# A change to a kernel

A Trainium2 kernel in raw Bass. Each change is traced through the code before it is run; then its result is given, and at the end why.

## The inputs

The reference program's inputs, by name, type and shape:

~~~text
L0_attn_x: float32 [2, 2048, 128]
L0_attn_Wdt: float32 [128, 128]
L0_attn_bdt: float32 [128]
L0_attn_WB: float32 [16, 128]
L0_attn_WC: float32 [16, 128]
L0_attn_A_log: float32 [128, 16]
L0_attn_Dp: float32 [128]
L0_ffn_router_w: float32 [64, 128]
L0_ffn_correction_bias: float32 [64]
L0_ffn_up_w: float32 [64, 128, 64]
L0_ffn_down_w: float32 [64, 64, 128]
L0_ffn_shared_up_w: float32 [128, 256]
L0_ffn_shared_down_w: float32 [256, 128]
~~~

## The kernel

This version passes the check below. Parts that the changes do not touch are left out, as marked.

~~~python
from contextlib import ExitStack
import numpy as np
import concourse.bass as bass
from concourse import mybir
F32 = mybir.dt.float32
F32R = mybir.dt.float32r
BF16 = mybir.dt.bfloat16
I32 = mybir.dt.int32
ALU = mybir.AluOpType
ACT = mybir.ActivationFunctionType
AX = mybir.AxisListType
P = 128
LOG1P = [0.999999970540657, -0.49999501516787703, 0.33319271342517287, -0.24844369892616386,
# ... lines 14 to 18 left out
def layer_program(nc, x_in, wdt_in, bdt_in, wb_in, wc_in, alog_in, dp_in, rw_in, cbias_in,
                  up_in, down_in, sup_in, sdown_in, out):
    BATCH, SEQ, D = x_in.shape
    N = wb_in.shape[0]
    E, _, I = up_in.shape
    SH = sup_in.shape[1]
    T = BATCH * SEQ
    CT = 512
    NCH = T // CT
    CPB = SEQ // CT
    KB = CT // P
# ... lines 30 to 38 stand in the diff
        return x_flat[bass.ds(c * CT, CT), :].rearrange("(k p) d -> p k d", p=P)
    def out_chunk(c):
        return out_flat[bass.ds(c * CT, CT), :].rearrange("(k p) d -> p k d", p=P)
    def col(v):
        return v.rearrange("(p a) -> p a", a=1)
    with ExitStack() as ctx:
        def sb(name, shape, dt=F32):
            return ctx.enter_context(nc.sbuf_tensor(name, shape, dt))
        def sem(name):
            return ctx.enter_context(nc.semaphore(name))
        up_hi, up_lo = sb("up_hi", [P, E * I], F32R), sb("up_lo", [P, E * I], F32R)
        down = sb("down", [P, PAIRS, D])
        sup_hi, sup_lo = sb("sup_hi", [P, SH], F32R), sb("sup_lo", [P, SH], F32R)
        sdown = sb("sdown", [P, SHP, D])
        proj_hi, proj_lo = sb("proj_hi", [P, 3, P], F32R), sb("proj_lo", [P, 3, P], F32R)
        onehot_e = sb("onehot_e", [P, E, I], F32R)
        onehot_bc = sb("onehot_bc", [P, 2 * N], F32R)
        ident = sb("ident", [P, P])
# ... lines 57 to 59 left out
        keep = sb("keep", [P, NCH])
        cbias = sb("cbias", [P, E])
        before = sb("before", [P, G, G])
        halves = sb("halves", [P, KB])
        dt_all, dtx_all, rest = sb("dt_all", [P, T]), sb("dtx_all", [P, T]), sb("rest", [P, T])
        bc_all = sb("bc_all", [P, T], F32R)
        x_hi, x_lo = sb("x_hi", [P, 2 * CT], F32R), sb("x_lo", [P, 2 * CT], F32R)
        comb = sb("comb", [P, 2 * CT], F32R)
        xs, xn = sb("xs", [P, KB, D]), sb("xn", [P, KB, D])
        stats, mv = sb("stats", [P, KB, 6]), sb("mv", [P, KB, 2])
        vare, rstd = sb("vare", [P, KB]), sb("rstd", [P, KB])
        xt = sb("xt", [P, CT])
# ... lines 72 to 86 stand in the diff
        prod, yacc = sb("prod", [P, 2, CT]), sb("yacc", [P, CT])
        ot, xr, res = sb("ot", [P, CT]), sb("xr", [P, KB, D]), sb("res", [P, KB, D])
        gmax = sb("gmax", [P, NCH])
        gm1, gmt, flag = sb("gm1", [P, 1]), sb("gmt", [1, 1]), sb("flag", [1, 1], I32)
        colb = sb("colb", [P, 2, P], F32R)
        ones = relu[:, 0, 0:P]
        bcs, hs, da = (relu[:, 1, o:o + 2 * w].rearrange("p (b n) -> p b n", b=2)
                       for o, w in ((0, 2 * N), (128, N), (192, N)))
        junk, ss, nrm, scl = sb("junk", [P, 2, N]), sb("ss", [P, 2]), sb("nrm", [P, 2]), sb("scl", [P, 2])
        up_raw = rest
# ... lines 97 to 102 left out
        oh64 = dtx_all[:, P:P + E]
        smallt = dtx_all[:, 512:512 + 3 * P]
        def bank(name):
            return ctx.enter_context(nc.psum_tensor(name, [P, CT], F32))
        U = [bank("U0"), bank("U1")]
        CB = bank("CB")
        DN = bank("DN")
# ... lines 110 to 119 stand in the diff
        xt_done, xhi_ready, xlo_ready = sem("xt_done"), sem("xhi_ready"), sem("xlo_ready")
        z_done, z_copied, wexp_ready, sp_ready, th_ready, dt_ready, dtx_ready = (
            sem("z_done"), sem("z_copied"), sem("wexp_ready"), sem("sp_ready"), sem("th_ready"),
            sem("dt_ready"), sem("dtx_ready"))
        bc_done, bchi_ready, bclo_ready = sem("bc_done"), sem("bchi_ready"), sem("bclo_ready")
        lg_done, lg_copied, lgt_done, sig_exp = sem("lg_done"), sem("lg_copied"), sem("lgt_done"), sem("sig_exp")
        cc_ready, ct_done, chi_ready, clo_ready = sem("cc_ready"), sem("ct_done"), sem("chi_ready"), sem("clo_ready")
        up_done, relu_done, sq_done, cb_done, mul_done, down_done = (
            sem("up_done"), sem("relu_done"), sem("sq_done"), sem("cb_done"), sem("mul_done"), sem("down_done"))
        tanh_done, exp_done, bb_done, bcc_done, db_done, scan_done = (
            sem("tanh_done"), sem("exp_done"), sem("bb_done"), sem("bcc_done"), sem("db_done"), sem("scan_done"))
        ym_done, yacc_done, carry_done, gram_done = (
            sem("ym_done"), sem("yacc_done"), sem("carry_done"), sem("gram_done"))
# ... lines 133 to 138 stand in the diff
            sem("s_col"), sem("s_bc"), sem("s_exp"), sem("s_ss"), sem("s_norm"),
            sem("s_sqrt"), sem("s_ot"), sem("s_otd"), sem("s_res"), sem("s_store"), sem("s_xr"))
        def wait(eng, s, value):
            if not isinstance(value, int) or value > 0:
                eng.wait_ge(s, value)
        def alone(eng):
            eng.sem_inc(passed, 1)
        def sl(c):
# ... lines 147 to 155 stand in the diff
            def then(self, ins):
                ins.then_inc(self.s, 1)
                self.n += 1
            def wait(self, by_itself=False):
                wait(self.eng, self.s, self.base + self.n)
                if by_itself:
                    alone(self.eng)
        block = ctx.enter_context(nc.Block())
        @block.sync
        def _(sp):
            for r in range(P // (2 * N)):
                sp.dma_start(small[2 * N * r:2 * N * r + N, 1, :], wb_in).then_inc(w_small, 16)
                sp.dma_start(small[2 * N * r + N:2 * N * (r + 1), 1, :], wc_in).then_inc(w_small, 16)
            sp.dma_start(small[:, 0, :], wdt_in).then_inc(w_small, 16)
            for r in range(P // E):
                sp.dma_start(small[E * r:E * (r + 1), 2, :], rw_in).then_inc(w_small, 16)
            sp.dma_start(xs[:, :, :], x_chunk(0)).then_inc(x_loaded, 16)
            sp.dma_start(alog, alog_in).then_inc(w_late, 16)
            sp.dma_start(bdt[:, :], col(bdt_in)).then_inc(w_late, 16)
# ... lines 175 to 186 stand in the diff
                    alone(sp)
                    sp.dma_start(xs[:, :, :], x_chunk(c + 1)).then_inc(x_loaded, 16)
                if not first:
                    sp.dma_start(xr[:, :, :], x_chunk(c - 1)).then_inc(xr_loaded, 16)
                    wait(sp, res_ready, c)
                    alone(sp)
                    sp.dma_start(out_chunk(c - 1), res[:, :, :]).then_inc(stored, 16)
                    sp.wait_ge(stored, 16 * c)
                    alone(sp)
            transfers(0, True, False)
            with sp.Fori(1, NCH - 1) as c:
                transfers(c, False, False)
            transfers(NCH - 1, False, True)
            transfers(NCH, False, True)
            sp.wait_ge(flag_ready, 1)
            safe = sp.value_load(flag[0:1, 0:1])
            with sp.If(safe == 0):
                with sp.Fori(0, NCH) as c:
                    sp.dma_start(xr[:, :, :], x_chunk(c)).then_inc(s_xr, 16)
                    sp.wait_ge(s_res, c + 1)
                    alone(sp)
                    sp.dma_start(out_chunk(c), res[:, :, :]).then_inc(s_store, 16)
                    sp.wait_ge(s_store, 16 * (c + 1))
                    alone(sp)
        @block.gpsimd
        def _(pool):
# ... lines 213 to 226 left out
            init(g.affine_select(out=before[:, :, :], in_=before[:, :, :], compare_op=ALU.is_gt, fill=0.0,
                                 base=0, pattern=[[1, G], [-1, G]], channel_multiplier=0))
# ... lines 229 to 234 left out
            def prep(pc, slot):
                chain = chains["p"]
                if slot == 2:
                    pool.wait_ge(var_ready, pc + 1)
                    alone(pool)
# ... lines 240 to 273 stand in the diff
                    pool.wait_ge(scan_done, c * N + n + 1)
                    alone(pool)
                    nxt = NCH - 1 if isinstance(c, int) and c == NCH - 1 else c + 1
                    g.tensor_tensor(carry[:, n:n + 1], h[:, n % 2, CT - 1:CT], keep[:, bass.ds(nxt, 1)],
                                    ALU.mult).then_inc(carry_done, 1)
                    if n:
                        pool.wait_ge(ym_done, c * N + n + 1)
# ... lines 281 to 290 stand in the diff
                assert last or chains["p"].n == POOL_PREP, chains["p"].n
            chains["p"] = Chain(pool, pool_prep, 0)
            pool.wait_ge(w_late, 5 * 16)
# ... lines 294 to 303 stand in the diff
            act_e.wait_ge(w_late, 5 * 16)
            a.activation(th, alog, ACT.Tanh, scale=0.1).then_inc(act_init, 1)
            act_e.wait_ge(act_init, 1)
            a.activation(ea, th, ACT.Exp, scale=10.0).then_inc(act_init, 1)
            a.activation(sup_hi[:, :], sup_raw, ACT.Copy).then_inc(act_init, 1)
# ... lines 309 to 344 stand in the diff
            def main(c, slot):
                s = c * SLOTS + slot
                n = slot // 2
                act_e.wait_ge(up_done, s + 1)
                wait(act_e, sq_done, s - 1)
                a.activation(relu[:, slot % 2, :], U[slot % 2][:, :], ACT.Relu).then_inc(relu_done, 1)
                if n < N and slot % 2 == 0:
                    wait(act_e, scan_done, c * N + n - 1)
                    alone(act_e)
                    a.activation(decay[:, n % 2, :], dt_all[:, sl(c)], ACT.Tanh, scale=a16[:, n:n + 1]).then_inc(tanh_done, 1)
                if n < N and slot % 2 == 1:
# ... lines 356 to 369 stand in the diff
                    if not last:
# ... lines 371 to 384 stand in the diff
                with act_e.Fori(0, SEQ) as t:
                    for b in range(2):
                        i = a.activation(da[:, b, :], a16[:, :], ACT.Tanh, scale=dt_all[:, bass.ds(t + b * SEQ, 1)])
                    i.then_inc(s_exp, 1)
                    act_e.wait_ge(s_exp, 2 * t + 1)
                    a.activation(da[:, :, :], da[:, :, :], ACT.Exp, scale=16.0).then_inc(s_exp, 1)
                    act_e.wait_ge(s_norm, t + 1)
                    a.activation(nrm[:, :], M[:, 64:66], ACT.Sqrt).then_inc(s_sqrt, 1)
        @block.vector
        def _(dve):
            v = nc.vector
            dve.wait_ge(act_init, 3)
            v.tensor_scalar(a16[:, :], ea, -1.0 / 16, None, ALU.mult).then_inc(dve_init, 1)
            v.memset(dtbias[:, :], -0.5 * DT_MID / DT_HALF).then_inc(dve_init, 1)
# ... lines 399 to 401 left out
            v.tensor_copy(onehot_e[:, :, :], oh64.unsqueeze(2).broadcast_to([P, E, I])).then_inc(dve_init, 1)
            dve.wait_ge(proj_ready, 1)
            v.tensor_tensor(proj_lo[:, :, :].rearrange("p a k -> p (a k)"), M[:, 0:3 * P],
                            proj_hi[:, :, :].rearrange("p a k -> p (a k)").bitcast(F32), ALU.subtract).then_inc(proj_ready, 1)
# ... lines 406 to 415 left out
            def prep(pc, slot):
                ch = chains["v"]
                def op(f, *args, **kw):
                    ch.wait(f in (v.max, v.match_replace))
                    ch.then(f(*args, **kw))
                if slot == 1:
                    dve.wait_ge(x_loaded, 16 * (pc + 1))
                    for k in range(KB):
                        i = v.bn_stats(stats[:, k, :], xs[:, k, :])
                    ch.then(i)
                    ch.wait(True)
                    for k in range(KB):
                        i = v.bn_aggr(mv[:, k, :], stats[:, k, :])
                    i.then_inc(var_ready, 1)
                if slot == 3:
                    dve.wait_ge(rstd_ready, pc + 1)
                    wait(dve, lgt_done, pc)
                    for k in range(KB):
# ... lines 434 to 454 stand in the diff
                    ch.wait()
                    v.tensor_tensor(t2a[:, :, :], t4a[:, :, 0:2], t4a[:, :, 2:4], ALU.max)
# ... lines 457 to 506 stand in the diff
            def mul(c, slot):
                s = c * SLOTS + slot
# ... lines 509 to 544 stand in the diff
                    chains["v"] = Chain(dve, dve_prep, (c + 1) * DVE_PREP)
                for slot in range(SLOTS):
                    n = slot // 2
                    if slot == 0:
                        dve.wait_ge(dtx_ready, c + 1)
                    if slot:
                        if slot <= PAIRS:
# ... lines 552 to 561 stand in the diff
                        v.tensor_tensor(db[:, :], dtx_all[:, sl(c)], BB[:, :], ALU.mult).then_inc(db_done, 1)
                    if slot % 2 == 1 and n < N:
                        dve.wait_ge(db_done, c * N + n + 1)
                        dve.wait_ge(exp_done, c * N + n + 1)
                        wait(dve, gram_done, c * N + n - 1)
                        wait(dve, carry_done, c * N + max(n - 1, 0))
                        initial = 0.0 if first else carry[:, n:n + 1]
                        v.tensor_tensor_scan(h[:, n % 2, :], decay[:, n % 2, :], db[:, :], initial,
                                             ALU.mult, ALU.add).then_inc(scan_done, 1)
                    if not last:
                        prep(c + 1, slot)
                assert last or chains["v"].n == DVE_PREP, chains["v"].n
# ... lines 574 to 586 stand in the diff
            v.tensor_reduce(gm1[:, :], gmax[:, :], axis=AX.X, op=ALU.max).then_inc(g_end, 1)
            dve.wait_ge(g_end, 2)
            v.tensor_reduce(gmt[:, :], GR[0:1, 0:P], axis=AX.X, op=ALU.max).then_inc(g_end, 1)
            dve.wait_ge(g_end, 3)
            v.tensor_scalar(flag[:, :], gmt[:, :], SAFE_SQUARE, None, ALU.is_lt).then_inc(flag_ready, 1)
            dve.wait_ge(flag_ready, 1)
            safe = dve.value_load(flag[0:1, 0:1])
            with dve.If(safe == 0):
# ... lines 595 to 638 left out
                with dve.Fori(0, NCH) as c:
                    v.tensor_tensor(ot[:, :], rest[:, sl(c)], dt_all[:, sl(c)], ALU.add).then_inc(s_ot, 1)
                    dve.wait_ge(s_otd, c + 1)
                    dve.wait_ge(s_xr, 16 * (c + 1))
                    v.tensor_tensor(res[:, :, :], M[:, :].rearrange("p (k d) -> p k d", k=KB), xr[:, :, :],
                                    ALU.add).then_inc(s_res, 1)
        @block.tensor
        def _(pe):
            mm = nc.tensor.matmul
            def three(dst, hi, lo, cols, start=True, stop=True):
                mm(dst, hi, x_hi[:, cols], start=start, stop=False)
                mm(dst, hi, x_lo[:, cols], start=False, stop=False)
                return mm(dst, lo, x_hi[:, cols], start=False, stop=stop)
            def transposes(src):
                for k in range(KB):
                    i = nc.tensor.transpose(M[:, k * P:(k + 1) * P], src(k), ident[:, :])
                return i
            pe.wait_ge(const_ready, 1)
            pe.wait_ge(w_small, 16 * (2 * (P // (2 * N)) + 1 + P // E))
# ... lines 658 to 696 stand in the diff
                    wait(pe, diag_done, c)
                pe.wait_ge(ym_done, c * N + n + 1)
                top = h[:, n % 2, :].bitcast(BF16).rearrange("p (t two) -> p t two", two=2)
                for k in range(KB):
                    hb = top[:, k * P:(k + 1) * P, 1]
                    i = mm(GR[:, k * P:(k + 1) * P], hb, hb, start=n == 0 and k == 0,
                           stop=n == N - 1 and k == KB - 1, skip_group_check=True)
                i.then_inc(gram_done, 1)
            def chunk(c, first, last):
                for slot in range(SLOTS):
                    s = c * SLOTS + slot
# ... lines 708 to 714 stand in the diff
                        three(U[slot % 2][:, :], up_hi[:, w], up_lo[:, w], par(c)).then_inc(up_done, 1)
# ... lines 716 to 727 stand in the diff
                           start=True, stop=True).then_inc(bb_done, 1)
                    if slot % 2 == 1 and n < N:
                        wait(pe, ym_done, c * N + n)
                        mm(BCC[:, :], onehot_bc[:, N + n:N + n + 1].broadcast_to([P, P]), bc_all[:, sl(c)],
# ... lines 732 to 742 stand in the diff
            def out_mm(c):
                pe.wait_ge(ot_ready, c + 1)
                wait(pe, clo_ready, c + 2 if not (isinstance(c, int) and c >= NCH - 2) else NCH)
                transposes(lambda k: ot[:, k * P:(k + 1) * P]).then_inc(ot_done, 1)
# ... lines 747 to 761 stand in the diff
            pe.wait_ge(flag_ready, 1)
            pe.wait_ge(res_ready, NCH)
            safe = pe.value_load(flag[0:1, 0:1])
            with pe.If(safe == 0):
                with pe.Fori(0, SEQ) as t:
                    pe.wait_ge(s_col, t + 1)
                    for b in range(2):
                        i = mm(M[:, 2 * N * b:2 * N * (b + 1)], colb[:, b, :], onehot_bc[:, :], start=True, stop=True)
                    i.then_inc(s_bc, 1)
                    pe.wait_ge(s_ss, t + 1)
                    mm(M[:, 64:66], ones[:, :], ss[:, :], start=True, stop=True).then_inc(s_norm, 1)
                with pe.Fori(0, NCH) as c:
                    pe.wait_ge(s_ot, c + 1)
                    transposes(lambda k: ot[:, k * P:(k + 1) * P]).then_inc(s_otd, 1)
# ... lines 776 to 791 left out
~~~

## The check

Each version is built for the chip and then run in the instruction-level simulator with its race detector on. The run must end, and the outputs must be finite and agree with the reference within bounds. A version can fail by a data race, a semaphore race, a deadlock, NaN or inf, wrong values, a read of memory that it has not written, or a refusal by the build. The simulator fills memory that was never written with NaN and refuses most reads of bytes that still belong to an earlier tile. The race detector takes semaphore waits and drains, with what follows from them, as order. Queue order serves between TensorE's matmuls and transposes, except in the row-tile case below; on another engine it does not order a compute instruction's write after an earlier compute instruction's read, whatever the distance. It also counts as data races, when nothing orders them, two engines on one PSUM bank and 32-partition quadrant, reads included; two matmuls from different row tiles of one tiling mode into one bank and quadrant; and two Pool instructions in which different Q7 cores both read or both write the same 16 partitions, the cores being counted from each operand's start partition. A wait on an engine's compute instruction covers its earlier compute instructions. Most reads of SBUF or PSUM bytes last written under another tensor's name are refused, padding included.

## Change 1, to the kernel above

~~~diff
--- before.py
+++ after.py
@@ -30,9 +30,9 @@
     PAIRS = E // 2
     SHP = SH // P
     SLOTS = PAIRS + SHP
+    QUARTERS = 4
     G, TOPG = 8, 4
     EG = E // G
-    RSTEPS = 11
     x_flat = x_in.rearrange("b l d -> (b l) d")
     out_flat = out.rearrange("b l d -> (b l) d")
     def x_chunk(c):
@@ -72,15 +72,17 @@
         zt, wexp, poly, zpos = sb("zt", [P, CT]), sb("wexp", [P, CT]), sb("poly", [P, CT]), sb("zpos", [P, CT])
         logit = xn[:, :, :].rearrange("p k d -> p (k d)")
         sig, sfc = sb("sig", [P, KB, E]), sb("sfc", [P, KB, E])
-        t4a, t4b = sb("t4a", [P, KB * G, 4]), sb("t4b", [P, KB * G, 4])
+        t4 = sb("t4", [P, 2, KB * G, 4])
+        t4a, t4b = t4[:, 0], t4[:, 1]
         t2a, t2b, t2c = sb("t2a", [P, KB * G, 2]), sb("t2b", [P, KB * G, 2]), sb("t2c", [P, KB * G, 2])
         g1a, g1b, g1c = sb("g1a", [P, KB * G]), sb("g1b", [P, KB * G]), sb("g1c", [P, KB * G])
-        cmp_a, cmp_b = sb("cmp_a", [P, KB * G, G]), sb("cmp_b", [P, KB * G, G])
         top8 = sb("top8", [P, KB, 8])
         masked, picked = sb("masked", [P, KB, E]), sb("picked", [P, KB, E])
+        cmp_a = t4[:, :, :, :].rearrange("p a g e -> p (a g e)").rearrange("p (g h) -> p g h", h=G)
+        cmp_b = picked[:, :, :].rearrange("p k e -> p (k e)").rearrange("p (g h) -> p g h", h=G)
         wsum, wrec = sb("wsum", [P, KB]), sb("wrec", [P, KB])
         cc = sb("cc", [P, KB, 2, E])
-        relu, sq, act = sb("relu", [P, 2, CT]), sb("sq", [P, 2, CT]), sb("act", [P, 2, CT])
+        relu, sq, act = sb("relu", [P, 2, CT]), sb("sq", [P, 2, CT]), sb("act", [P, 3, CT])
         decay, db = sb("decay", [P, 2, CT]), sb("db", [P, CT])
         h = sb("h", [P, 2, CT])
         carry = sb("carry", [P, N])
@@ -110,10 +112,12 @@
         BB, BCC = bank("BB"), bank("BCC")
         GR = bank("GR")
         M = bank("M")
-        w_small, w_up, w_down, w_late = sem("w_small"), sem("w_up"), sem("w_down"), sem("w_late")
+        w_small, w_late, w_sdown = sem("w_small"), sem("w_late"), sem("w_sdown")
+        w_up = [sem(f"w_up{q}") for q in range(QUARTERS)]
+        w_down = [sem(f"w_down{q}") for q in range(QUARTERS)]
         const_ready, pool_init = sem("const_ready"), sem("pool_init")
-        wt_ready, proj_ready, up_split, act_init, dve_init = (
-            sem("wt_ready"), sem("proj_ready"), sem("up_split"), sem("act_init"), sem("dve_init"))
+        wt_ready, proj_ready, up_high, up_split, act_init, dve_init = (
+            sem("wt_ready"), sem("proj_ready"), sem("up_high"), sem("up_split"), sem("act_init"), sem("dve_init"))
         x_loaded, xr_loaded, stored = sem("x_loaded"), sem("xr_loaded"), sem("stored")
         dve_prep, pool_prep, act_prep = sem("dve_prep"), sem("pool_prep"), sem("act_prep")
         var_ready, rstd_ready, xn_ready = sem("var_ready"), sem("rstd_ready"), sem("xn_ready")
@@ -133,6 +137,7 @@
         rest_done, ot_ready, ot_done, res_ready, diag_done, gmax_done = (
             sem("rest_done"), sem("ot_ready"), sem("ot_done"), sem("res_ready"), sem("diag_done"), sem("gmax_done"))
         g_end, flag_ready = sem("g_end"), sem("flag_ready")
+        ot_begun = sem("ot_begun")
         passed = sem("passed")
         s_step_dve = sem("s_step_dve")
         s_col, s_bc, s_exp, s_ss, s_norm, s_sqrt, s_ot, s_otd, s_res, s_store, s_xr = (
@@ -147,9 +152,10 @@
             return bass.ds(c * CT, CT)
         def par(c):
             return bass.ds((c % 2) * CT, CT)
-        DVE_PREP = 23 + 2 * KB
+        DVE_PREP = 24 + 2 * KB
         POOL_PREP = 18
         ACT_PREP = 1
+        SPLIT_AT = [1, 8, 16]
         class Chain:
             def __init__(self, eng, s, base):
                 self.eng, self.s, self.base, self.n = eng, s, base, 0
@@ -175,12 +181,13 @@
             sp.dma_start(dp[:, :], col(dp_in)).then_inc(w_late, 16)
             sp.dma_start(cbias[:, :], cbias_in.rearrange("(a e) -> a e", a=1).broadcast_to([P, E])).then_inc(w_late, 16)
             sp.dma_start(sup_raw, sup_in).then_inc(w_late, 16)
-            for q in range(4):
-                e0, e1 = q * E // 4, (q + 1) * E // 4
+            for q in range(QUARTERS):
+                e0, e1 = q * E // QUARTERS, (q + 1) * E // QUARTERS
                 sp.dma_start(up_raw[:, e0 * I:e1 * I].rearrange("p (e i) -> p e i", i=I),
-                             up_in[e0:e1].rearrange("e h i -> h e i")).then_inc(w_up, 16)
-            sp.dma_start(down[:, :, :], down_in.rearrange("(j e) i h -> (e i) j h", e=2)).then_inc(w_down, 16)
-            sp.dma_start(sdown[:, :, :], sdown_in.rearrange("(j p) h -> p j h", p=P)).then_inc(w_down, 16)
+                             up_in[e0:e1].rearrange("e h i -> h e i")).then_inc(w_up[q], 16)
+                sp.dma_start(down[:, e0 // 2:e1 // 2, :],
+                             down_in[e0:e1].rearrange("(j e) i h -> (e i) j h", e=2)).then_inc(w_down[q], 16)
+            sp.dma_start(sdown[:, :, :], sdown_in.rearrange("(j p) h -> p j h", p=P)).then_inc(w_sdown, 16)
             def transfers(c, first, last):
                 if not last:
                     wait(sp, xn_ready, c + 1)
@@ -240,34 +247,37 @@
                     chain.then(g.tensor_scalar(vare[:, :], mv[:, :, 1], 1e-5, None, ALU.add))
                     chain.wait(True)
                     g.tensor_tensor(rstd[:, :], vare[:, :], halves[:, :], ALU.pow).then_inc(rstd_ready, 1)
-                if slot == 8:
+                if slot == 10:
                     pool.wait_ge(xlo_ready, pc + 1)
                     pool.wait_ge(xhi_ready, pc + 1)
                     alone(pool)
                     chain.then(g.tensor_tensor(xt[:, :], x_hi[:, par(pc)].bitcast(F32),
                                                x_lo[:, par(pc)].bitcast(F32), ALU.add))
-                if slot == 11:
+                if slot == 13:
                     pool.wait_ge(wexp_ready, pc + 1)
                     alone(pool)
                     chain.then(g.tensor_scalar(poly[:, :], wexp[:, :], LOG1P[-1], LOG1P[-2], ALU.mult, ALU.add))
-                if 12 <= slot < 12 + len(LOG1P) - 2:
-                    k = len(LOG1P) - 3 - (slot - 12)
+                k, add = divmod(slot - 14, 2)
+                if slot >= 14 and k < len(LOG1P) - 1 and not (add and k == len(LOG1P) - 2):
                     chain.wait(True)
-                    chain.then(g.tensor_tensor(poly[:, :], poly[:, :], wexp[:, :], ALU.mult))
-                    chain.wait(True)
-                    chain.then(g.tensor_scalar(poly[:, :], poly[:, :], LOG1P[k], None, ALU.add))
-                if slot == 19:
-                    chain.wait(True)
-                    chain.then(g.tensor_tensor(poly[:, :], poly[:, :], wexp[:, :], ALU.mult))
+                    if add:
+                        chain.then(g.tensor_scalar(poly[:, :], poly[:, :], LOG1P[-3 - k], None, ALU.add))
+                    else:
+                        chain.then(g.tensor_tensor(poly[:, :], poly[:, :], wexp[:, :], ALU.mult))
+                if slot == 14 + 2 * (len(LOG1P) - 2) + 1:
                     chain.wait(True)
                     g.tensor_tensor(poly[:, :], poly[:, :], zpos[:, :], ALU.add).then_inc(sp_ready, 1)
-                if slot == 23:
+                if slot == 32:
                     pool.wait_ge(dt_ready, pc + 1)
                     alone(pool)
                     if isinstance(pc, int) and pc == 0:
-                        pool.wait_ge(up_split, 2)
+                        pool.wait_ge(up_split, 1)
                     g.tensor_tensor(rest[:, sl(pc)], xt[:, :], dp[:, 0:1].broadcast_to([P, CT]), ALU.mult)
                     g.tensor_tensor(dtx_all[:, sl(pc)], dt_all[:, sl(pc)], xt[:, :], ALU.mult).then_inc(dtx_ready, 1)
+            def out_begin(c):
+                wait(pool, yacc_done, (c + 1) * (N - 1))
+                alone(pool)
+                g.tensor_tensor(ot[:, :], rest[:, sl(c)], yacc[:, :], ALU.add).then_inc(ot_begun, 1)
             def main(c, slot):
                 if slot % 2 == 0 and 2 <= slot <= 2 * N:
                     n = slot // 2 - 1
@@ -281,10 +291,12 @@
                         wait(pool, yacc_done, c * (N - 1) + n - 1)
                         g.tensor_tensor(yacc[:, :], yacc[:, :], prod[:, n % 2, :], ALU.add).then_inc(yacc_done, 1)
             chains = {}
-            def chunk(c, last):
+            def chunk(c, first, last):
                 if not last:
                     chains["p"] = Chain(pool, pool_prep, (c + 1) * POOL_PREP)
                 for slot in range(SLOTS):
+                    if slot == 0 and not first:
+                        out_begin(c - 1)
                     main(c, slot)
                     if not last:
                         prep(c + 1, slot)
@@ -294,10 +306,11 @@
             pool.wait_ge(act_init, 3)
             for slot in range(SLOTS):
                 prep(0, slot)
-            chunk(0, False)
+            chunk(0, True, False)
             with pool.Fori(1, NCH - 1) as c:
-                chunk(c, False)
-            chunk(NCH - 1, True)
+                chunk(c, False, False)
+            chunk(NCH - 1, False, True)
+            out_begin(NCH - 1)
         @block.scalar
         def _(act_e):
             a = nc.scalar
@@ -309,36 +322,36 @@
             act_e.wait_ge(wt_ready, 3)
             a.activation(proj_hi[:, :, :].rearrange("p a k -> p (a k)"), M[:, 0:3 * P], ACT.Copy).then_inc(proj_ready, 1)
             def prep(pc, slot):
-                if slot == 6:
+                if slot == 8:
                     act_e.wait_ge(xt_done, pc + 1)
                     alone(act_e)
                     a.activation(x_hi[:, par(pc)], M[:, :], ACT.Copy).then_inc(xhi_ready, 1)
-                if slot == 9:
+                if slot == 11:
                     act_e.wait_ge(z_done, pc + 1)
                     wait(act_e, sp_ready, pc)
                     a.activation(zt[:, :], M[:, :], ACT.Identity, bias=bdt[:, 0:1]).then_inc(z_copied, 1)
                     act_e.wait_ge(z_copied, pc + 1)
                     a.activation(zpos[:, :], zt[:, :], ACT.Relu)
                     a.activation(wexp[:, :], zt[:, :], ACT.Abs).then_inc(act_prep, 1)
-                if slot == 10:
+                if slot == 12:
                     act_e.wait_ge(act_prep, pc + 1)
                     a.activation(wexp[:, :], wexp[:, :], ACT.Exp, scale=-1.0).then_inc(wexp_ready, 1)
-                if slot == 11:
+                if slot == 13:
                     act_e.wait_ge(bc_done, pc + 1)
                     alone(act_e)
                     a.activation(bc_all[:, sl(pc)], M[:, :], ACT.Copy).then_inc(bchi_ready, 1)
-                if slot == 14:
+                if slot == 16:
                     act_e.wait_ge(lg_done, pc + 1)
                     a.activation(logit[:, :], M[:, :], ACT.Copy).then_inc(lg_copied, 1)
-                if slot == 16:
+                if slot == 18:
                     act_e.wait_ge(lgt_done, pc + 1)
                     a.activation(sig[:, :, :].rearrange("p k e -> p (k e)"), M[:, 0:KB * E], ACT.Exp,
                                  scale=-1.0).then_inc(sig_exp, 1)
-                if slot == 21:
+                if slot == 30:
                     act_e.wait_ge(sp_ready, pc + 1)
                     a.activation(zt[:, :], poly[:, :], ACT.Tanh, scale=0.5 / DT_HALF,
                                  bias=dtbias[:, 0:1]).then_inc(th_ready, 1)
-                if slot == 31:
+                if slot == 33:
                     act_e.wait_ge(ct_done, pc + 1)
                     alone(act_e)
                     a.activation(comb[:, par(pc)], M[:, :], ACT.Copy).then_inc(chi_ready, 1)
@@ -356,14 +369,19 @@
                     act_e.wait_ge(tanh_done, c * N + n + 1)
                     a.activation(decay[:, n % 2, :], decay[:, n % 2, :], ACT.Exp, scale=16.0).then_inc(exp_done, 1)
                 act_e.wait_ge(relu_done, s + 1)
-                if slot < PAIRS:
+                if slot < 2:
+                    wait(act_e, down_done, s - 1)
+                else:
                     wait(act_e, mul_done, c * PAIRS + slot - 1)
-                    a.activation(sq[:, slot % 2, :], relu[:, slot % 2, :], ACT.Square).then_inc(sq_done, 1)
-                else:
-                    wait(act_e, down_done, s - 1)
-                    a.activation(act[:, slot % 2, :], relu[:, slot % 2, :], ACT.Square).then_inc(sq_done, 1)
-            def chunk(c, last):
+                a.activation(sq[:, slot % 2, :], relu[:, slot % 2, :], ACT.Square).then_inc(sq_done, 1)
+            def split_up(q):
+                cols = slice(q * E * I // QUARTERS, (q + 1) * E * I // QUARTERS)
+                act_e.wait_ge(w_up[q], 16)
+                a.activation(up_hi[:, cols], up_raw[:, cols], ACT.Copy).then_inc(up_high, 1)
+            def chunk(c, first, last):
                 for slot in range(SLOTS):
+                    if first and slot in SPLIT_AT:
+                        split_up(1 + SPLIT_AT.index(slot))
                     if slot == 0:
                         act_e.wait_ge(dt_ready, c + 1)
                     main(c, slot)
@@ -371,14 +389,13 @@
                         prep(c + 1, slot)
             act_e.wait_ge(dve_init, 2)
             for slot in range(SLOTS):
-                if slot == 17:
-                    act_e.wait_ge(w_up, 16 * 4)
-                    a.activation(up_hi[:, :], up_raw[:, :], ACT.Copy).then_inc(up_split, 1)
+                if slot == 19:
+                    split_up(0)
                 prep(0, slot)
-            chunk(0, False)
+            chunk(0, True, False)
             with act_e.Fori(1, NCH - 1) as c:
-                chunk(c, False)
-            chunk(NCH - 1, True)
+                chunk(c, False, False)
+            chunk(NCH - 1, False, True)
             act_e.wait_ge(flag_ready, 1)
             safe = act_e.value_load(flag[0:1, 0:1])
             with act_e.If(safe == 0):
@@ -434,21 +451,23 @@
                         i = v.tensor_scalar(xn[:, k, :], xs[:, k, :], mv[:, k, 0:1], rstd[:, k:k + 1],
                                             ALU.subtract, ALU.mult)
                     i.then_inc(xn_ready, 1)
-                if slot == 7:
+                if slot == 9:
                     dve.wait_ge(xhi_ready, pc + 1)
                     v.tensor_tensor(x_lo[:, par(pc)], M[:, :], x_hi[:, par(pc)].bitcast(F32),
                                     ALU.subtract).then_inc(xlo_ready, 1)
-                if slot == 12:
+                if slot == 14:
                     dve.wait_ge(bchi_ready, pc + 1)
                     v.tensor_tensor(bc_all[E:P, sl(pc)], M[E:P, :], bc_all[E:P, sl(pc)].bitcast(F32),
                                     ALU.subtract).then_inc(bclo_ready, 1)
-                if slot == 17:
+                if slot == 19:
                     dve.wait_ge(sig_exp, pc + 1)
                     ch.then(v.tensor_scalar(sig[:, :, :], sig[:, :, :], 1.0, None, ALU.add))
-                    op(v.reciprocal, sig[:, :, :], sig[:, :, :])
+                    op(v.reciprocal, sig[:, 0:KB // 2, :], sig[:, 0:KB // 2, :])
+                if slot == 20:
+                    op(v.reciprocal, sig[:, KB // 2:KB, :], sig[:, KB // 2:KB, :])
                     op(v.tensor_tensor, sfc[:, :, :], sig[:, :, :],
                        cbias[:, :].unsqueeze(1).broadcast_to([P, KB, E]), ALU.add)
-                if slot == 18:
+                if slot == 21:
                     ch.wait()
                     v.tensor_tensor(t4a[:, :, :], sfc_g[:, :, 0:4], sfc_g[:, :, 4:8], ALU.max)
                     ch.then(v.tensor_tensor(t4b[:, :, :], sfc_g[:, :, 0:4], sfc_g[:, :, 4:8], ALU.min))
@@ -457,50 +476,51 @@
                     v.tensor_tensor(t2b[:, :, :], t4a[:, :, 0:2], t4a[:, :, 2:4], ALU.min)
                     ch.then(v.tensor_tensor(t2c[:, :, :], t4b[:, :, 0:2], t4b[:, :, 2:4], ALU.max))
                     op(v.tensor_tensor, t2b[:, :, :], t2b[:, :, :], t2c[:, :, :], ALU.max)
-                if slot == 19:
+                if slot == 22:
                     ch.wait()
                     v.tensor_tensor(g1a[:, :], t2a[:, :, 0], t2a[:, :, 1], ALU.max)
                     v.tensor_tensor(g1b[:, :], t2a[:, :, 0], t2a[:, :, 1], ALU.min)
                     ch.then(v.tensor_tensor(g1c[:, :], t2b[:, :, 0], t2b[:, :, 1], ALU.max))
                     op(v.tensor_tensor, g1b[:, :], g1b[:, :], g1c[:, :], ALU.max)
                     op(v.tensor_tensor, g1a[:, :], g1a[:, :], g1b[:, :], ALU.add)
-                if slot == 20:
+                if slot == 23:
                     ch.wait()
                     v.tensor_tensor(c3, gs_h(), gs_g(), ALU.is_gt)
                     ch.then(v.tensor_tensor(d3, gs_h(), gs_g(), ALU.is_equal))
                     op(v.tensor_tensor, d3, d3, before[:, :, :].unsqueeze(1).broadcast_to([P, KB, G, G]), ALU.mult)
+                if slot == 24:
                     op(v.tensor_tensor, cmp_a[:, :, :], cmp_a[:, :, :], cmp_b[:, :, :], ALU.add)
-                if slot == 21:
                     op(v.tensor_reduce, g1b[:, :], cmp_a[:, :, :], axis=AX.X, op=ALU.add)
                     op(v.tensor_scalar, g1c[:, :], g1b[:, :], TOPG - 0.5, None, ALU.is_lt)
+                if slot == 25:
                     op(v.tensor_tensor, masked[:, :, :].rearrange("p k (g e) -> p (k g) e", g=G), sfc_g,
                        dup(g1c[:, :], EG), ALU.mult)
                     op(v.tensor_scalar, masked[:, :, :], masked[:, :, :], 0.0, None, ALU.add)
-                if 22 <= slot < 22 + KB:
-                    k = slot - 22
+                if 26 <= slot < 26 + KB:
+                    k = slot - 26
                     op(v.max, top8[:, k, :], masked[:, k, :])
                     op(v.match_replace, out=picked[:, k, :], in_to_replace=top8[:, k, :], in_values=masked[:, k, :],
                        imm_value=-3.0e38)
-                if slot == 26:
+                if slot == 30:
                     op(v.tensor_tensor, picked[:, :, :], picked[:, :, :], masked[:, :, :], ALU.not_equal)
                     op(v.tensor_tensor, picked[:, :, :], picked[:, :, :], sig[:, :, :], ALU.mult)
                     op(v.tensor_reduce, wsum[:, :], picked[:, :, :], axis=AX.X, op=ALU.add)
-                if slot == 27:
+                if slot == 31:
                     op(v.tensor_scalar, wsum[:, :], wsum[:, :], 1e-20, None, ALU.add)
                     op(v.reciprocal, wrec[:, :], wsum[:, :])
                     op(v.tensor_scalar, wrec[:, :], wrec[:, :], 2.5, None, ALU.mult)
-                if slot == 28:
+                if slot == 32:
                     ch.wait()
                     wait(dve, ct_done, pc)
                     for r in range(2):
                         i = v.tensor_tensor(cc[:, :, r, :], picked[:, :, :],
                                             wrec[:, :].unsqueeze(2).broadcast_to([P, KB, E]), ALU.mult)
                     i.then_inc(cc_ready, 1)
-                if slot == 22:
+                if slot == 31:
                     dve.wait_ge(th_ready, pc + 1)
                     v.tensor_scalar(dt_all[:, sl(pc)], zt[:, :], 2.0 * DT_HALF, DT_MID, ALU.mult,
                                     ALU.add).then_inc(dt_ready, 1)
-                if slot == 32:
+                if slot == 33:
                     dve.wait_ge(chi_ready, pc + 1)
                     v.tensor_tensor(comb[E:P, par(pc)], M[E:P, :], comb[E:P, par(pc)].bitcast(F32),
                                     ALU.subtract).then_inc(clo_ready, 1)
@@ -509,36 +529,45 @@
                 m = c * PAIRS + slot
                 dve.wait_ge(sq_done, s + 1)
                 dve.wait_ge(cb_done, m + 1)
-                wait(dve, down_done, s - 1)
-                v.tensor_tensor(act[:, slot % 2, :], sq[:, slot % 2, :], CB[:, :], ALU.mult).then_inc(mul_done, 1)
+                wait(dve, down_done, s - 2)
+                v.tensor_tensor(act[:, slot % 3, :], sq[:, slot % 2, :], CB[:, :], ALU.mult).then_inc(mul_done, 1)
             def ymul(c, n):
                 dve.wait_ge(scan_done, c * N + n + 1)
                 dve.wait_ge(bcc_done, c * N + n + 1)
                 if n == 0:
-                    wait(dve, ot_ready, c)
+                    wait(dve, ot_begun, c)
                     dst = yacc[:, :]
                 else:
                     wait(dve, yacc_done, c * (N - 1) + n - 2)
                     dst = prod[:, n % 2, :]
                 v.tensor_tensor(dst, h[:, n % 2, :], BCC[:, :], ALU.mult).then_inc(ym_done, 1)
-            diag = ot[:, :].rearrange("p (k t) -> p k t", k=KB)
+            diag = res[:, :, :]
+            def norms(c, part):
+                if part == 0:
+                    dve.wait_ge(gram_done, (c + 1) * N)
+                    if not isinstance(c, int) or c > 0:
+                        dve.wait_ge(xr_loaded, 16 * (c + 1))
+                    v.tensor_tensor(diag, GR[:, :].rearrange("p (k t) -> p k t", k=KB),
+                                    ident[:, :].unsqueeze(1).broadcast_to([P, KB, P]), ALU.mult).then_inc(diag_done, 1)
+                else:
+                    dve.wait_ge(diag_done, c + 1)
+                    v.tensor_reduce(gmax[:, bass.ds(c, 1)], diag, axis=AX.XY, op=ALU.max).then_inc(gmax_done, 1)
             def finish(c):
                 dve.wait_ge(down_done, (c + 1) * SLOTS)
+                dve.wait_ge(ot_begun, c + 1)
+                v.tensor_tensor(ot[:, :], ot[:, :], DN[:, :], ALU.add).then_inc(ot_ready, 1)
                 v.tensor_tensor(rest[:, sl(c)], rest[:, sl(c)], DN[:, :], ALU.add).then_inc(rest_done, 1)
-                dve.wait_ge(gram_done, (c + 1) * N)
-                v.tensor_tensor(diag, GR[:, :].rearrange("p (k t) -> p k t", k=KB),
-                                ident[:, :].unsqueeze(1).broadcast_to([P, KB, P]), ALU.mult).then_inc(diag_done, 1)
-                dve.wait_ge(diag_done, c + 1)
-                v.tensor_reduce(gmax[:, bass.ds(c, 1)], diag, axis=AX.XY, op=ALU.max).then_inc(gmax_done, 1)
-                dve.wait_ge(rest_done, c + 1)
-                dve.wait_ge(yacc_done, (c + 1) * (N - 1))
-                dve.wait_ge(gmax_done, c + 1)
-                v.tensor_tensor(ot[:, :], rest[:, sl(c)], yacc[:, :], ALU.add).then_inc(ot_ready, 1)
             def result(c):
                 dve.wait_ge(ot_done, c + 1)
                 dve.wait_ge(xr_loaded, 16 * (c + 1))
+                dve.wait_ge(gmax_done, c + 1)
                 v.tensor_tensor(res[:, :, :], M[:, :].rearrange("p (k d) -> p k d", k=KB), xr[:, :, :],
                                 ALU.add).then_inc(res_ready, 1)
+            def split_up(q):
+                cols = slice(q * E * I // QUARTERS, (q + 1) * E * I // QUARTERS)
+                dve.wait_ge(up_high, q + 1)
+                v.tensor_tensor(up_lo[:, cols], up_raw[:, cols], up_hi[:, cols].bitcast(F32),
+                                ALU.subtract).then_inc(up_split, 1)
             chains = {}
             def chunk(c, first, last):
                 if not last:
@@ -552,10 +581,14 @@
                             mul(c, slot - 1)
                     if slot % 2 == 0 and 1 <= n <= N:
                         ymul(c, n - 1)
-                    if slot == 1 and not first:
+                    if slot < 2 and not first:
+                        norms(c - 1, slot)
+                    if slot == 2 and not first:
                         finish(c - 1)
-                    if slot == 4 and not first:
+                    if slot == 6 and not first:
                         result(c - 1)
+                    if first and slot in SPLIT_AT:
+                        split_up(1 + SPLIT_AT.index(slot))
                     if slot % 2 == 0 and n < N:
                         dve.wait_ge(bb_done, c * N + n + 1)
                         wait(dve, scan_done, c * N + n)
@@ -574,13 +607,14 @@
             chains["v"] = Chain(dve, dve_prep, 0)
             for slot in range(SLOTS):
                 prep(0, slot)
-                if slot == 21:
-                    dve.wait_ge(up_split, 1)
-                    v.tensor_tensor(up_lo[:, :], up_raw[:, :], up_hi[:, :].bitcast(F32), ALU.subtract).then_inc(up_split, 1)
+                if slot == 30:
+                    split_up(0)
             chunk(0, True, False)
             with dve.Fori(1, NCH - 1) as c:
                 chunk(c, False, False)
             chunk(NCH - 1, False, True)
+            norms(NCH - 1, 0)
+            norms(NCH - 1, 1)
             finish(NCH - 1)
             result(NCH - 1)
             dve.wait_ge(gmax_done, NCH)
@@ -658,39 +692,43 @@
             for k in range(3):
                 nc.tensor.transpose(M[:, k * P:(k + 1) * P], small[:, k, :], ident[:, :]).then_inc(wt_ready, 1)
             def prep(pc, slot):
-                if slot == 5:
+                if slot == 7:
                     pe.wait_ge(xn_ready, pc + 1)
                     wait(pe, clo_ready, pc)
                     if not isinstance(pc, int) or pc > 1:
                         pe.wait_ge(res_ready, pc - 1)
                     transposes(lambda k: xn[:, k, :]).then_inc(xt_done, 1)
-                if slot == 8:
+                if slot == 10:
                     pe.wait_ge(xlo_ready, pc + 1)
                     three(M[:, :], proj_hi[:, 0, :], proj_lo[:, 0, :], par(pc)).then_inc(z_done, 1)
-                if slot == 10:
+                if slot == 12:
                     pe.wait_ge(z_copied, pc + 1)
                     three(M[:, :], proj_hi[:, 1, :], proj_lo[:, 1, :], par(pc)).then_inc(bc_done, 1)
-                if slot == 13:
+                if slot == 15:
                     pe.wait_ge(bclo_ready, pc + 1)
                     three(M[:, :], proj_hi[:, 2, :], proj_lo[:, 2, :], par(pc)).then_inc(lg_done, 1)
-                if slot == 15:
+                if slot == 17:
                     pe.wait_ge(lg_copied, pc + 1)
                     alone(pe)
                     for k in range(KB):
                         i = nc.tensor.transpose(M[:, k * E:(k + 1) * E], logit[0:E, k * P:(k + 1) * P], ident[0:E, 0:E])
                     i.then_inc(lgt_done, 1)
-                if slot == 30:
+                if slot == 32:
                     pe.wait_ge(cc_ready, pc + 1)
                     transposes(lambda k: cc[:, k, :, :].rearrange("p r e -> p (r e)")).then_inc(ct_done, 1)
             def down_mm(c, slot):
                 s = c * SLOTS + slot
                 if slot < PAIRS:
                     pe.wait_ge(mul_done, c * PAIRS + slot + 1)
-                    w = down[:, slot, :]
+                    w, a = down[:, slot, :], act[:, slot % 3, :]
                 else:
                     pe.wait_ge(sq_done, s + 1)
-                    w = sdown[:, slot - PAIRS, :]
-                mm(DN[:, :], w, act[:, slot % 2, :], start=slot == 0, stop=slot == SLOTS - 1).then_inc(down_done, 1)
+                    w, a = sdown[:, slot - PAIRS, :], sq[:, slot % 2, :]
+                mm(DN[:, :], w, a, start=slot == 0, stop=slot == SLOTS - 1).then_inc(down_done, 1)
+            def cb_mm(c, slot):
+                wait(pe, mul_done, c * PAIRS + slot)
+                mm(CB[:, :], onehot_e[:, 2 * slot:2 * slot + 2, :].rearrange("p e i -> p (e i)"),
+                   comb[:, par(c)], start=True, stop=True).then_inc(cb_done, 1)
             def gram(c, n):
                 pe.wait_ge(scan_done, c * N + n + 1)
                 if n == 0:
@@ -708,7 +746,8 @@
                     n = slot // 2
                     if slot == 0:
                         pe.wait_ge(xlo_ready, c + 1)
-                        pe.wait_ge(clo_ready, c + 1)
+                    if first and slot % (PAIRS // QUARTERS) == 0 and slot < PAIRS:
+                        pe.wait_ge(up_split, slot // (PAIRS // QUARTERS) + 1)
                     wait(pe, relu_done, s - 1)
                     w = slice(slot * P, (slot + 1) * P)
                     if slot < PAIRS:
@@ -716,12 +755,21 @@
                     else:
                         w = slice((slot - PAIRS) * P, (slot - PAIRS + 1) * P)
                         three(U[slot % 2][:, :], sup_hi[:, w], sup_lo[:, w], par(c)).then_inc(up_done, 1)
-                    if slot >= 2:
-                        if slot == 2:
-                            wait(pe, rest_done, c)
-                        down_mm(c, slot - 2)
-                    elif not first:
-                        down_mm(c - 1, SLOTS - 2 + slot)
+                    if 1 <= slot <= PAIRS:
+                        if slot == 1:
+                            pe.wait_ge(clo_ready, c + 1)
+                        cb_mm(c, slot - 1)
+                    if slot == 3:
+                        wait(pe, rest_done, c)
+                    if slot >= 3:
+                        if first and (slot - 3) % (PAIRS // QUARTERS) == 0 and slot - 3 < PAIRS:
+                            pe.wait_ge(w_down[(slot - 3) // (PAIRS // QUARTERS)], 16)
+                        down_mm(c, slot - 3)
+                    elif slot == 0 and not first:
+                        down_mm(c - 1, SLOTS - 3)
+                        down_mm(c - 1, SLOTS - 2)
+                    elif slot == 1 and not first:
+                        down_mm(c - 1, SLOTS - 1)
                     if slot % 2 == 0 and n < N:
                         wait(pe, db_done, c * N + n)
                         mm(BB[:, :], onehot_bc[:, n:n + 1].broadcast_to([P, P]), bc_all[:, sl(c)],
@@ -732,11 +780,7 @@
                            start=True, stop=True).then_inc(bcc_done, 1)
                     if slot % 2 == 1 and 1 <= n <= N:
                         gram(c, n - 1)
-                    if slot < PAIRS:
-                        wait(pe, mul_done, c * PAIRS + slot)
-                        mm(CB[:, :], onehot_e[:, 2 * slot:2 * slot + 2, :].rearrange("p e i -> p (e i)"),
-                           comb[:, par(c)], start=True, stop=True).then_inc(cb_done, 1)
-                    if slot == 3 and not first:
+                    if slot == 4 and not first:
                         out_mm(c - 1)
                     if not last:
                         prep(c + 1, slot)
@@ -747,15 +791,14 @@
             pe.wait_ge(proj_ready, 2)
             for slot in range(SLOTS):
                 prep(0, slot)
-            pe.wait_ge(up_split, 2)
-            pe.wait_ge(w_down, 32)
             pe.wait_ge(dve_init, 3)
+            pe.wait_ge(w_sdown, 16)
             chunk(0, True, False)
             with pe.Fori(1, NCH - 1) as c:
                 chunk(c, False, False)
             chunk(NCH - 1, False, True)
-            down_mm(NCH - 1, SLOTS - 2)
-            down_mm(NCH - 1, SLOTS - 1)
+            for slot in (3, 2, 1):
+                down_mm(NCH - 1, SLOTS - slot)
             out_mm(NCH - 1)
             pe.wait_ge(g_end, 1)
             mm(GR[0:1, 0:P], gm1[:, 0:1], ident[:, :], start=True, stop=True).then_inc(g_end, 1)
~~~

### Trace

1. The hunks in order, with no judgement yet.
- Constants: QUARTERS=4 is added and RSTEPS is dropped.
- Buffers: t4a/t4b become halves of `t4`. `cmp_a` becomes a view of `t4` and `cmp_b` a view of `picked`. `act` gets 3 slots.
- Semaphores: `w_up[q]`, `w_down[q]`, `w_sdown`, `up_high` and `ot_begun` are added.
- DVE_PREP goes from 23+2KB to 24+2KB. SPLIT_AT=[1,8,16].
- SP: `down` is loaded in quarters.
- Pool: prep slots move, the polynomial is spread out, and `out_begin` writes `ot`.
- ACT: slots move, shared slots square into `sq`, and up is split per quarter.
- DVE: slots move, `mul` uses `slot % 3`, `diag` is now `res`, and `norms`/`finish`/`result` are separated.
- PE: CB runs one slot late, down three slots late, and `out_mm` is at slot 4.

2. Sizes. `M[:, 64:66]` follows 2·2N columns, so N=16. `sfc_g` is split 0:4 and 4:8, so EG=8, E=64 and PAIRS=32. I=64 and KB=4. `gram` for n-1=15 runs at slot 33 and every finish waits for it, so SLOTS≥34. `SHP = SH // P` is printed and the inputs give `L0_ffn_shared_up_w` as [128, 256], so SHP=2. With SHP=2, SLOTS=34 and the last prep slot, 33, exists. A larger SHP would make the new ACT wait `mul_done, c*PAIRS+slot-1` at slot 34 ask for 33 of 32 products. No printed line shows such a shape.

3. Chain counts. DVE: slot 1 gives 1, slot 19 gives 2, slot 20 gives 2, slot 21 gives 3, slot 22 gives 3, slot 23 gives 2, slot 24 gives 3, slot 25 gives 2, slots 26–29 give 2KB, and slots 30 and 31 give 3 each. The sum is 24+2KB, as asserted. Pool: the old code put its last product at slot 19=12+len-2, so len=9. The new slots 14..28 hold 8 products and 7 additions. With vare, xt and the first poly the total is 18. `LOG1P[-3 - k]` runs over indices 6 down to 0, and slot 29 adds zpos.

4. Do the aliases clobber live data? `cmp_a` needs 32·8=256 words and `t4` has 2·32·4=256. `picked` has 4·64=256. c3/d3 are written at slot 23 after `ch.wait()`, which covers the slot 21 reads of t4a/t4b. The reader of `picked` in the previous prep (cc, slot 32) precedes this prep's chain increments, which slot 23 waits for. `match_replace` at slot 26 waits past the last `cmp_b` read at slot 24. Each view keeps its parent tensor, so no read crosses names. The definitions of c3/d3 are left out.

5. Up weights and `up_raw = rest`. Quarter q is 1024 columns, which is 8 slots. PE waits for up_split 1,2,3,4 at slots 0,8,16,24. DVE supplies 1 in prep 0 and then 2,3,4 at slots 1,8,16. ACT splits before its `main` in those slots, so DVE's `up_high, q + 1` waits only on ACT work at or before the same slot, and no cycle forms. Pool overwrites rest 0:512 after `up_split, 1`. Prep(1) overwrites 512:1024, still quarter 0. Prep(2) touches 1024 onward in chunk 1 behind `dt_ready`≥3, a DVE instruction later than all splits. DVE had itself waited for ACT's copies.

6. Down weights. PE waits for `w_down[0..3]` at slots 3,11,19,27, before pairs 0,8,16,24. `w_sdown` is waited for earlier. Each semaphore has one DMA, so the Trainium skill's DMA warning about two in-flight DMAs sharing a count does not apply.

7. `sq` reuse with SLOTS=34. Slot 0 of chunk c waits for down_done 34c-1, which covers shared slot 32, the last reader of sq[0]. Slot 1 waits for 34c, covering slot 33. Slot 2 waits for mul_done 32c+1 (mul 0). Slots 32 and 33 wait for 32c+31 and 32c+32, which are muls 30 and 31. Could slot 0 hang? PE slot 0 issues up, then down 31 and 32, which need mul 31 (DVE slot 32) and square 32. All of these are earlier, so it closes.

8. `act` reuse. `mul` waits for down_done s-2, meaning slot-3 is consumed. At slot 0 the wait is 34c-2, which covers down 31 of the previous chunk and so every act reader. `down_mm` of slot-3 is issued at PE slot `slot`, while `mul(slot)` is at DVE slot+1, so the order has no cycle.

9. CB. `cb_mm(slot-1)` waits for mul_done 32c+slot-1, so the bank has been read. DVE's mul at slot k+1 needs CB from PE slot k+1, issued before that slot's down, BB or gram. At slot 1 PE first waits for `clo_ready, c+1`, raised at DVE slot 33 of the previous chunk.

10. DN. Chunk slots give pairs 0..30, then 31 and 32 at slot 0 and 33 at slot 1. The tail (3,2,1) gives 31,32,33. DVE `finish(c-1)` at slot 2 waits for 34c. It reads DN twice and the second read raises rest_done. PE waits for `rest_done, c` at slot 3 before the start matmul, which also covers the first read.

11. `ot` is now written by Pool. Is PE's transpose of the previous ot finished? `out_begin(c)` waits for `yacc_done` 15(c+1). The last Pool addition waited for ym_done 16(c+1), from DVE slot 32 of chunk c. At slot 6 of that chunk DVE had waited for `ot_done, c` in `result(c-1)`. The order reaches Pool. Pool's own write of rest precedes those additions, and its wait on yacc_done covers it. DVE changes rest only after `ot_begun, c + 1`.

12. `yacc` and `prod`. `ymul(c,0)` waits for `ot_begun, c`, so Pool has read yacc. `ymul(c,1)` asks for only 15c-1 on yacc_done while prod[1] was last read by addition 15c. Is this a race? The preceding ot_begun wait covers all of Pool's earlier additions, so it does not race. Pool slot 0 depends only on previous-chunk work, so DVE slot 2 can wait for it.

13. `diag = res`. A store of res may still be reading when `norms(c,0)` writes. For c>0 it waits for `xr_loaded, 16 * (c + 1)`. SP issues that load in transfers(c+1), after `sp.wait_ge(stored, 16 * c)`, which ends store c-1. That load needs xn_ready c+2, from chunk c slot 3, while norms runs in chunk c+1 slot 0, so it does not hang. For c=0 nothing has been stored. `result` waits for gmax_done before overwriting the diagonal. PE gram 0 at slot 3 waits for diag_done c, raised at DVE slot 0.

14. M bank: out_mm at slot 4 waits for clo_ready c+1 and ot_ready. result is at slot 6. PE slot 7 waits for res_ready pc-1=c. The sequence then runs ACT 8, DVE 9, PE 10, ACT 11, PE 12, ACT 13, DVE 14, PE 15, ACT 16, PE 17, ACT 18, each behind the other's semaphore. PE 32 waits for cc_ready, itself after sig_exp. ACT 33 and DVE 33 close the chunk. No two engines meet in the bank.

15. Late softplus: Pool 29, ACT 30, DVE 31, Pool 32, with DVE slot 0 waiting for dtx_ready. ACT reuses zt at slot 11, after its slot 0 wait for dt_ready. Pool reuses xt at slot 10 behind xlo_ready, which follows DVE's dtx_ready wait. Startup: DVE's split at slot 30 precedes dt_ready, so Pool's two waits at slot 32 are met.

16. Space and operands. `act` grows by 2 KiB and the removed cmp buffers free 2 KiB. Pool's new operation is SBUF only, as the Trainium skill requires of GpSimd. The new DVE addition has one PSUM input. The fallback reads rest after DVE's own g_end waits, which follow finish.

17. Weighing: no fault is found. The riskiest new access is Pool's write of `ot`, closed by `pool.wait_ge(ym_done, c * N + n + 1)` through DVE's ot_done wait. What remains is the view definitions. The forecast is a pass.

Verdict before the run: it passes the check (chance of passing: 84 in 100).

### Result

The version passed the check.

## Why change 1 passed

A near version failed with a semaphore race:

~~~text
SemaphoreRace: SP (I-77) increments semaphore 101:w_late from 80 to 96 and is not ordered after Activation (I-820)'s wait for it >= 80, which can be met by SP (I-64) (incremented it to 16), SP (I-65) (incremented it to 32), SP (I-66) (incremented it to 48), SP (I-67) (incremented it to 64), SP (I-68) (incremented it to 80) and also by SP (I-65) (incremented it to 32), SP (I-66) (incremented it to 48), SP (I-67) (incremented it to 64), SP (I-68) (incremented it to 80) and this update: on hardware the wait may pass after either.
~~~

From that version to this one:

~~~diff
--- before.py
+++ after.py
@@ -113,5 +113,5 @@
         GR = bank("GR")
         M = bank("M")
-        w_small, w_late = sem("w_small"), sem("w_late")
+        w_small, w_late, w_sdown = sem("w_small"), sem("w_late"), sem("w_sdown")
         w_up = [sem(f"w_up{q}") for q in range(QUARTERS)]
         w_down = [sem(f"w_down{q}") for q in range(QUARTERS)]
@@ -188,5 +188,5 @@
                 sp.dma_start(down[:, e0 // 2:e1 // 2, :],
                              down_in[e0:e1].rearrange("(j e) i h -> (e i) j h", e=2)).then_inc(w_down[q], 16)
-            sp.dma_start(sdown[:, :, :], sdown_in.rearrange("(j p) h -> p j h", p=P)).then_inc(w_late, 16)
+            sp.dma_start(sdown[:, :, :], sdown_in.rearrange("(j p) h -> p j h", p=P)).then_inc(w_sdown, 16)
             def transfers(c, first, last):
                 if not last:
@@ -303,5 +303,5 @@
                 assert last or chains["p"].n == POOL_PREP, chains["p"].n
             chains["p"] = Chain(pool, pool_prep, 0)
-            pool.wait_ge(w_late, 6 * 16)
+            pool.wait_ge(w_late, 5 * 16)
             pool.wait_ge(act_init, 3)
             for slot in range(SLOTS):
@@ -793,5 +793,5 @@
                 prep(0, slot)
             pe.wait_ge(dve_init, 3)
-            pe.wait_ge(w_late, 16 * 6)
+            pe.wait_ge(w_sdown, 16)
             chunk(0, True, False)
             with pe.Fori(1, NCH - 1) as c:
~~~

The risky place is the wait on shared setup loads. ACT runs `act_e.wait_ge(w_late, 5 * 16)`. In this version five SP loads raise `w_late`: alog, bdt, dp, cbias and sup_raw. The total is 80, so the wait can pass only when all five have landed. The load of `sdown` raises `w_sdown` alone, and PE waits for it with `pe.wait_ge(w_sdown, 16)`.

The near version had `sdown` raise `w_late` as a sixth load. Pool and PE waited for 96, but ACT still waited for 80. The message names exactly this: SP (I-77) takes `w_late` from 80 to 96, unordered with Activation (I-820)'s wait for 80. That wait can be met by I-64 to I-68, or by I-65 to I-68 with I-77, in which case I-64's load need not have landed.

The rule comes from the message: different increments must not be able to meet one wait. The Trainium skill's DMA page gives the chip reason: loads finish independently, and a later load's increments can fill the count. That a chip run would read early bytes is not run.

The other risky reuses are closed by printed lines: `ot` by `pool.wait_ge(ym_done, c * N + n + 1)`, and `act` by `wait(dve, down_done, s - 2)`.

The trace in hindsight. The forecast was right. Step 6 came nearest: it noted that `w_sdown` and each `w_down` semaphore have one DMA. It never counted `w_late`, whose five loads and 80 are what the near version broke.

Step 2 is false in "every finish waits for it": the new `finish` waits for `down_done` and `ot_begun`. The wait for `gram_done` is in `norms`. The bound of at least 34 slots still follows from that wait.

These counts hold on recount: DVE_PREP 32, POOL_PREP 18, down pairs 0..30 then 31, 32, 33.

The pass fits SHP=2, for the tested shape, since 35 or more slots would hang ACT. Step 4 rested on the left-out definitions of `c3` and `d3`.

To carry over. When a change moves DMA loads between semaphores, count all loads that raise each one and compare the total with every engine's wait on it. A wait below the total can be met by a later load in place of an earlier one, unless the later load is ordered after the wait or after the loads that the wait counts.
